# A change to a kernel

A Trainium2 kernel in raw Bass. Each change is traced through the code before it is run; then its result is given, and at the end why.

## The inputs

From the reference program:

~~~python
kernel_name = 'mk_xattn_ffn_d1_seqx_r4_7cec41'
~~~

The reference program's inputs, by name, type and shape:

~~~text
x: float32 [32, 256, 256]
ctx_1024: float32 [32, 77, 256]
mask_BxS2_bk0: bool [32, 77]
L0_xattn_ln_x_g: float32 [256]
L0_xattn_ln_x_b: float32 [256]
L0_xattn_ln_l_g: float32 [256]
L0_xattn_ln_l_b: float32 [256]
L0_xattn_q_gamma: float32 [64]
L0_xattn_k_gamma: float32 [64]
L0_xattn_W_q: float32 [256, 256]
L0_xattn_W_kv: float32 [256, 512]
L0_xattn_W_out: float32 [256, 256]
L0_xattn_b_out: float32 [256]
L0_ffn_gate_weight: float32 [8, 256]
L0_ffn_gate_bias: float32 [8]
L0_ffn_up_weights: float32 [8, 128, 256]
L0_ffn_down_weights: float32 [8, 256, 128]
L0_ffn_shared_up_weight: float32 [512, 256]
L0_ffn_shared_down_weight: float32 [256, 512]
~~~

## The kernel

This version passes the check below. Parts that the changes do not touch are left out, as marked.

~~~python
from contextlib import ExitStack
from itertools import accumulate
import concourse.bass as bass
from concourse import mybir
F32 = mybir.dt.float32
F32R = mybir.dt.float32r
BF16 = mybir.dt.bfloat16
I32 = mybir.dt.int32
U32 = mybir.dt.uint32
U8 = mybir.dt.uint8
ALU = mybir.AluOpType
ACT = mybir.ActivationFunctionType
# ... lines 13 to 15 left out
MASKED = 3.0e38
# ... lines 17 to 24 stand in the diff
    B, S, D = x.shape
    C = ctx_in.shape[1]
    P = 128
    DH = q_gamma.shape[0]
    H = D // DH
    T = S // P
    FT = D // P
    KEYS = S + C
# ... lines 33 to 35 left out
    E = gate_t.shape[1]
# ... lines 37 to 44 left out
    SPARSE = sum(SEGMENTS)
    GROUPS = SPARSE // 2
    ROWS = S
    CAP = max(SEGMENTS) * S
    ends = list(accumulate(SEGMENTS))
    segment_of = [s for s, n in enumerate(SEGMENTS) for _ in range(n)]
    tile_counts = [(n * S * TOP_K + E * (ROWS - 1)) // ROWS for n in SEGMENTS]
    tile_base = [0] + list(accumulate(tile_counts))
    TILES = tile_base[-1]
    NT = max(tile_counts)
    REGION = CAP + ROWS
# ... lines 56 to 77 stand in the diff
    combined = [c for b in range(B) for c in gather_in[b]] + late
    turn = {c: k for k, c in enumerate(combined)}
    assert sorted(combined) == list(range(SPARSE))
    pairs_of = [2 if f < SPARSE else PAIRS for f in range(B)]
    pairs_to = [0] + list(accumulate(pairs_of))
    downs_to = [0] + list(accumulate(1 if f < SPARSE else E + 1 for f in range(B)))
    accs_to = [0] + list(accumulate(1 if f < SPARSE else ACC for f in range(B)))
    def job(f):
        return f // 2 if f < SPARSE else GROUPS + f - SPARSE
    xs = [nc.dram_tensor(f"xs_{i}", (SEG_ROWS, D), F32) for i in range(len(SEGMENTS))]
    ys = [nc.dram_tensor(f"ys_{i}", (tile_counts[i] * ROWS, D), F32) for i in range(len(SEGMENTS))]
# ... lines 89 to 92 left out
    with ExitStack() as stack:
        def sb(name, shape, dt=F32):
            return stack.enter_context(nc.sbuf_tensor(name, shape, dt))
        def sem(name):
            return stack.enter_context(nc.semaphore(name))
        ident = sb("ident", [P, P])
# ... lines 99 to 108 left out
        stage = sb("stage", [P, 8 * 4 * D])
# ... lines 110 to 117 stand in the diff
        x1 = stage[:, 28 * D:32 * D].rearrange("p (r t d) -> p r t d", r=2, t=T)
# ... lines 119 to 205 left out
        place = sb("place", [P, 2 * T, E])
        pick_w = sb("pick_w", [P, GROUPS, 2 * T * TOP_K])
        pick_row = sb("pick_row", [P, 2, 2 * T * TOP_K], U32)
# ... lines 209 to 218 left out
        tile_at = sb("tile_at", [1, TILES], I32)
        pad_at = sb("pad_at", [1, len(SEGMENTS), E], I32)
        tile_e = sb("tile_e", [1, TILES], I32)
# ... lines 222 to 228 stand in the diff
        relu2 = sb("relu2", [P, 2, 2 * S])
        HID_RING = 3
        hid_hi = sb("hid_hi", [P, HID_RING, 2 * S], F32R)
        hid_lo = sb("hid_lo", [P, HID_RING, 2 * S], F32R)
# ... lines 233 to 235 left out
        up_ps = stack.enter_context(nc.psum_tensor("up_ps", [P, 2, 512], F32))
        down_ps = stack.enter_context(nc.psum_tensor("down_ps", [P, 2, 512], F32))
        weights_in, up_in, down_in = sem("weights_in"), sem("up_in"), sem("down_in")
        vectors_in = sem("vectors_in")
        x_loaded, c_loaded, mask_loaded = sem("x_loaded"), sem("c_loaded"), sem("mask_loaded")
# ... lines 241 to 250 stand in the diff
        xt_ps, tile_up_ps, tile_down_ps, place_ps = sem("xt_ps"), sem("tile_up_ps"), sem("tile_down_ps"), sem("place_ps")
        xt_hi_done, xt_lo_done, y_done = sem("xt_hi_done"), sem("xt_lo_done"), sem("y_done")
        tile_relu_done, tile_relu2_done = sem("tile_relu_done"), sem("tile_relu2_done")
        tile_hi_done, tile_lo_done = sem("tile_hi_done"), sem("tile_lo_done")
        sel_done, hot_step, pick_w_done, place_step, pick_row_done = (sem("sel_done"), sem("hot_step"), sem("pick_w_done"),
                                                                      sem("place_step"), sem("pick_row_done"))
        table_step, sum_step, sum_done, row_step = sem("table_step"), sem("sum_step"), sem("sum_done"), sem("row_step")
# ... lines 258 to 286 left out
        TABLE_STEPS = 12
        READ = TOP_K * T * DMA
        SPREAD = 2 * READ
# ... lines 290 to 292 left out
        def tile_segment(n):
            return max(i for i in range(len(SEGMENTS)) if tile_base[i] <= n)
        def placing(b):
            g = (b - 3) // 2
            return g if b % 2 == 1 and 0 <= g < GROUPS else None
# ... lines 298 to 301 left out
        def _(sp):
# ... lines 303 to 310 left out
            def store(f):
                if f < SPARSE:
                    sp.wait_ge(acc_done, accs_to[f + 1])
                    sp.dma_start(base_d[f].rearrange("(t p) d -> p t d", p=P), acc[:]).then_inc(base_stored, DMA)
                else:
                    sp.wait_ge(acc_done, accs_to[f + 1])
                    sp.dma_start(out[f].rearrange("(t p) d -> p t d", p=P), acc[:]).then_inc(stored, DMA)
            def keep_weights():
                sp.wait_ge(w_hi_done, 3)
                sp.wait_ge(w_lo_done, 3)
                for half, (up, down) in enumerate(((up_hi, down_hi), (up_lo, down_lo))):
                    for k in range(FT):
                        cols = slice(half * D + k * P, half * D + (k + 1) * P)
                        sp.dma_start(up_d[:, :, cols].rearrange("e p c -> p e c"),
                                     up[:, k, FS * P:F * P].rearrange("p (e c) -> p e c", e=E).bitcast(F32)
                                     ).then_inc(scratch_in, DMA)
                    sp.dma_start(down_d[:, :, half * D:(half + 1) * D].rearrange("e p n -> p e n"),
                                 down[:, FS:F, :].bitcast(F32)).then_inc(scratch_in, DMA)
            def clear_spare():
# ... lines 330 to 332 left out
                for seg in range(len(SEGMENTS)):
                    for i in range(SPARE):
                        row = E * REGION + i * ROWS
                        sp.dma_start(xs[seg][row:row + ROWS, :].rearrange("(p t) d -> p t d", t=T), zero).then_inc(zero_in, DMA)
            def pad(seg):
                sp.wait_ge(table_step, (seg + 1) * TABLE_STEPS)
                sp.wait_ge(zero_in, (1 + len(SEGMENTS) * SPARE) * DMA)
# ... lines 340 to 382 stand in the diff
                if use > 0:
                    sp.wait_ge(sum_stored[ring], use * DMA)
                sp.dma_start(summed[:, ring, :, :], base_d[c].rearrange("(t p) d -> p t d", p=P)).then_inc(base_in[ring], DMA)
            def store_sum(c):
                ring, use = row_sem(c)
                sp.wait_ge(sum_done, turn[c] + 1)
# ... lines 389 to 397 left out
            def step(b, experts, following):
                if following and b > 0:
# ... lines 400 to 402 left out
                if b == 2:
# ... lines 404 to 424 stand in the diff
                sp.wait_ge(sum_stored[ring], len(combined[ring::2]) * DMA)
        @block.tensor
        def _(pe):
            def split_product(out_ap, stationary, moving, first, last):
                (s_hi, s_lo), (m_hi, m_lo) = stationary, moving
                nc.tensor.matmul(out_ap, s_hi, m_hi, start=first, stop=False)
                nc.tensor.matmul(out_ap, s_hi, m_lo, start=False, stop=False)
# ... lines 432 to 451 stand in the diff
                    pe.wait_ge(q_lo_done, b)
                for ft in range(FT):
                    up_bank_free(ft)
                    for t in range(T):
                        nc.tensor.transpose(up_ps[:, ft, t * P:(t + 1) * P], x_hat[:, t, ft * P:(ft + 1) * P], ident[:])
                    nc.tensor.transpose(up_ps[:, ft, S:KEYS], c_hat[:, ft * P:(ft + 1) * P],
                                        ident[0:C, 0:C]).then_inc(lnt_ps, 1)
# ... lines 459 to 558 left out
            def project_out(b, t, following):
                if following:
                    pe.wait_ge(ln_full_done, (b + 2) * FT)
                else:
                    up_bank_free(1)
                pe.wait_ge(at_hi_done, b * T + t + 1)
                pe.wait_ge(at_lo_done, b * T + t + 1)
                for k in range(FT):
                    cols = slice(t * P, (t + 1) * P)
                    last = split_product(up_ps[:, 1, t * D:(t + 1) * D], (at_hi[:, k, cols], at_lo[:, k, cols]),
                                         (w_hi[:, k, 3 * D:4 * D], w_lo[:, k, 3 * D:4 * D]), k == 0, k == FT - 1)
                if t == T - 1:
                    last.then_inc(out_ps, 1)
# ... lines 572 to 589 left out
            def up(b, p, first, following=True):
                if first and p == 0:
                    pe.wait_ge(w_lo_done, 3)
                if p == 0:
                    pe.wait_ge(x2_hi_done, (b + 1) * FT)
                    pe.wait_ge(x2_lo_done, (b + 1) * FT)
                    if following:
                        pe.wait_ge(q_lo_done, b + 2)
                up_bank_free(p % 2)
                pairs_read[p % 2] = pairs_to[b] + p + 1
                for j in range(2):
                    for k in range(FT):
                        cols = slice((2 * p + j) * P, (2 * p + j + 1) * P)
                        last = split_product(up_ps[:, p % 2, j * S:(j + 1) * S], (up_hi[:, k, cols], up_lo[:, k, cols]),
                                             (x2_hi[:, k, :], x2_lo[:, k, :]), k == 0, k == FT - 1)
                last.then_inc(up_done, 1)
# ... lines 606 to 609 left out
            def down_shared(b, t):
                if t == 0:
                    pe.wait_ge(hid_hi_done, pairs_to[b] + SP_PAIRS)
                    pe.wait_ge(hid_lo_done, pairs_to[b] + SP_PAIRS)
                    down_bank_free(0)
                for f in range(FS):
                    last = split_product(down_ps[:, 0, t * D:(t + 1) * D], hidden(f, t),
                                         (down_hi[:, f, :], down_lo[:, f, :]), f == 0, f == FS - 1)
                if t == T - 1:
                    last.then_inc(down_done, 1)
                    acc_read[0] = accs_to[b] + 1
# ... lines 621 to 631 left out
            def place_tokens(g):
# ... lines 633 to 636 left out
                for q in range(2 * T):
                    n = 2 * T - q
                    last = nc.tensor.matmul(attn_ps[:, 3, 64 + (q + 1) * E:64 + (2 * T + 1) * E], ones[:],
                                            sel[:, q, :].unsqueeze(1).to_broadcast([P, n, E]),
# ... lines 641 to 665 stand in the diff
                pe.wait_ge(tile_lo_done, n + 1)
                down_bank_free(0)
                for t in range(T):
                    rows = slice(t * P, (t + 1) * P)
# ... lines 670 to 683 stand in the diff
                f, f_first = (b - 1, isinstance(b, int) and b == 1)
                dense = experts and f >= SPARSE
# ... lines 686 to 737 stand in the diff
                transpose_probs(b, 7)
# ... lines 739 to 760 stand in the diff
            pe.wait_ge(w_lo_done, 1)
# ... lines 762 to 766 left out
            up(B - 1, 0, False, False)
            router(B - 1)
# ... lines 769 to 782 left out
        def _(act):
# ... lines 784 to 821 left out
            def softmax(b, u, first):
                act.wait_ge(neg_max_done, b * T + u // H + 1)
                if not first:
                    act.wait_ge(row_inv_done, b * T)
                nc.scalar.activation(masked[:, u, :], masked[:, u, :], ACT.Exp, bias=neg_max[:, u:u + 1],
                                     scale=q_scale[:, u:u + 1], accum_out=row_sum[:, u:u + 1]).then_inc(prob_done, 1)
# ... lines 828 to 839 left out
            def attn_high(b, t, first):
# ... lines 841 to 844 left out
                nc.scalar.activation(at_hi[:, :, cols], attn[:, :, cols], ACT.Copy).then_inc(at_hi_done, 1)
            def x2_high(b, first):
                if not first:
                    act.wait_ge(up_done, pairs_to[b])
                for ft, bank in enumerate((attn_ps[:, 3, 0:S], up_ps[:, 1, 0:S])):
                    act.wait_ge(x2t_ps, b * FT + ft + 1)
                    nc.scalar.activation(x2_hi[:, ft, :], bank, ACT.Copy).then_inc(x2_hi_done, 1)
# ... lines 852 to 858 left out
            def hidden(b, p, first):
                k = pairs_to[b] + p
                act.wait_ge(up_done, k + 1)
                nc.scalar.activation(relu_sb[:, p % 2, :], up_ps[:, p % 2, :], ACT.Relu).then_inc(relu_done, 1)
# ... lines 863 to 865 left out
                    act.wait_ge(hid_lo_done, k - 1)
# ... lines 867 to 896 stand in the diff
                f, f_first = b - 1, isinstance(b, int) and b == 1
                dense = experts and f >= SPARSE
                if first:
# ... lines 900 to 905 stand in the diff
                    act.wait_ge(down_in, DMA)
                    split_hi(2, down_hi[:], down_stage)
                if experts:
# ... lines 909 to 954 stand in the diff
# ... lines 955 to 967 left out
        def _(dve):
# ... lines 969 to 1256 left out
            def find_rows(seg):
# ... lines 1258 to 1260 left out
                for g in range((ends[seg] - SEGMENTS[seg]) // 2, ends[seg] // 2):
# ... lines 1262 to 1266 left out
                    dve.wait_ge(jump_done, seg + 1)
# ... lines 1268 to 1272 left out
                    nc.vector.tensor_tensor(pick_from[:, g, :], row, shift[:], ALU.add).then_inc(pick_from_done, 1)
            def xt_low(n):
                dve.wait_ge(xt_hi_done, n + 1)
                nc.vector.tensor_tensor(xt_lo[:], down_ps[:, 1, :].rearrange("p (k s) -> p k s", k=FT), xt_hi[:],
                                        ALU.subtract).then_inc(xt_lo_done, 1)
            def tile_high(n):
                dve.wait_ge(tile_relu2_done, n + 1)
# ... lines 1280 to 1290 stand in the diff
                g, q = c // 2, c % 2 * T
# ... lines 1292 to 1294 left out
                for j in range(TOP_K):
                    for t in range(T):
                        if j > 0:
                            dve.wait_ge(sum_step, turn[c] * T + t + 1)
                        last = nc.vector.scalar_tensor_tensor(
# ... lines 1300 to 1305 left out
            def hidden_high(b, p):
                dve.wait_ge(relu2_done, pairs_to[b] + p + 1)
                if b <= SPARSE:
                    used = {0: 0, 1: 0, 2: 0, 3: 1, 4: 1, 5: 3}[p]
                else:
                    used = {0: -4, 1: -2, 2: 0, 3: 1, 4: 1, 5: 3}[p]
                if downs_to[b] + used > 0:
                    dve.wait_ge(down_done, downs_to[b] + used)
                nc.vector.tensor_copy(hid_hi[:, p % HID_RING, :], relu2[:, p % 2, :]).then_inc(hid_hi_done, 1)
            def add_shared(b):
                dve.wait_ge(down_done, downs_to[b] + 1)
                if b == 0:
                    dve.wait_ge(zero_in, (1 + len(SEGMENTS) * SPARE) * DMA)
                if b > 0:
                    dve.wait_ge(base_stored, min(b, SPARSE) * DMA)
                if b > SPARSE:
                    dve.wait_ge(stored, (b - SPARSE) * DMA)
                nc.vector.tensor_tensor(acc[:], down_ps[:, 0, :].rearrange("p (t d) -> p t d", d=D), x1[:, b % 2, :, :],
                                        ALU.add).then_inc(acc_done, 1)
# ... lines 1325 to 1333 left out
            def split_lo(dst, src, hi):
                nc.vector.tensor_tensor(dst, src, hi, ALU.subtract).then_inc(w_lo_done, 1)
            def step(b, experts, following):
                first = isinstance(b, int) and b == 0
                f, f_first = b - 1, isinstance(b, int) and b == 1
                dense = experts and f >= SPARSE
                group = experts and not dense and f % 2 == 1
                def high(p):
                    if dense:
                        hidden_high(f, p)
                def add(e):
                    if dense:
                        add_expert(f, e)
                def routing(*levels):
                    if dense or group:
# ... lines 1349 to 1357 stand in the diff
                if first:
                    dve.wait_ge(w_hi_done, 2)
                    split_lo(up_lo[:], up_stage, up_hi[:])
                    dve.wait_ge(w_hi_done, 3)
# ... lines 1362 to 1414 stand in the diff
                    ln_high(b + 1, False)
                if b - 1 in ends:
# ... lines 1417 to 1429 stand in the diff
                if following:
# ... lines 1431 to 1443 stand in the diff
            last.then_inc(head_sel_done, 1)
            for j in range(TOP_K):
# ... lines 1446 to 1484 left out
        def _(pool):
# ... lines 1486 to 1519 left out
            def hidden_low(b, p):
                pool.wait_ge(hid_hi_done, pairs_to[b] + p + 1)
                nc.gpsimd.tensor_tensor(hid_lo[:, p % HID_RING, :], relu2[:, p % 2, :], hid_hi[:, p % HID_RING, :],
                                        ALU.subtract).then_inc(hid_lo_done, 1)
# ... lines 1524 to 1543 stand in the diff
                seg = segment_of[c]
# ... lines 1545 to 1552 stand in the diff
                        pool.indirect_dma_start(yg[:, ring, j, t, :], None, ys[seg][:, :],
                                                bass.IndirectOffsetOnAxis(pick_from[:, g, col:col + 1], 0)
                                                ).then_inc(gathered[ring], DMA)
            def step(b, experts, following):
                first = isinstance(b, int) and b == 0
                f = b - 1
                dense = experts and f >= SPARSE
# ... lines 1560 to 1595 stand in the diff
                rows = slice(h * DH, (h + 1) * DH)
# ... lines 1597 to 1602 left out
            nc.gpsimd.memset(mask_row[:, 0:S], 0.0)
# ... lines 1604 to 1641 left out
def kernel(x, ctx_1024, mask_BxS2_bk0, L0_xattn_ln_x_g, L0_xattn_ln_x_b, L0_xattn_ln_l_g, L0_xattn_ln_l_b,
# ... lines 1643 to 1649 left out
    up, down = np.asarray(L0_ffn_up_weights), np.asarray(L0_ffn_down_weights)
    experts, inner, dim = up.shape
# ... lines 1652 to 1660 left out
    for name, a in zip(_INS, given):
        a = np.ascontiguousarray(a)
        arrays[f"in_{name}"] = a
        args.append(nc.dram_tensor(f"in_{name}", a.shape, mybir.dt.from_np(a.dtype), kind="ExternalInput").ap())
# ... lines 1665 to 1668 left out
~~~

## The check

Each version is built for the chip and then run in the instruction-level simulator with its race detector on. The run must end, and the outputs must be finite and agree with the reference within bounds. A version can fail by a data race, a semaphore race, a deadlock, NaN or inf, wrong values, a read of memory that it has not written, or a refusal by the build. The simulator fills memory that was never written with NaN and refuses most reads of bytes that still belong to an earlier tile.

## Change 1, to the kernel above

~~~diff
--- before.py
+++ after.py
@@ -17,8 +17,9 @@
 ROUTED_SCALE = 2.5
 DMA = 16
 TOP_K = 2
-SEGMENTS = (4, 10, 8, 4)
-SLOT_STEPS = ((6, 16), (16, 24), (24, 28), (28, 30))
+SEGMENTS = (4, 8, 8)
+TILE_SITES = ((59, 131), (131, 203), (203, 256))
+SITES = 9
 GATHERS = 2
 def build(nc, x, ctx_in, mask, g_x, b_x, g_l, b_l, q_gamma, k_gamma, w_q, w_kv, w_out, b_out,
           gate_t, gate_bias, up_t, down_t, out):
@@ -56,22 +57,23 @@
     SPARE = E - 1
     SEG_ROWS = E * REGION + SPARE * ROWS
     assert all(n % 2 == 0 for n in SEGMENTS) and SPARSE < B
-    slots_in = {b: [] for b in range(B)}
-    for seg, (start, stop) in enumerate(SLOT_STEPS):
-        first_tile, m = tile_base[seg], tile_counts[seg]
-        assert start >= ends[seg] + 2
-        for k in range(m + 2):
-            b = start + k * (stop - start) // (m + 2)
-            slots_in[b].append(tuple(first_tile + k - lag if 0 <= k - lag < m else None for lag in (2, 1, 0)))
-    PLACES = (1, 2, 0, 4, 3, 5, 6, 7)
-    def slots_at(b, place):
-        n = len(slots_in[b])
-        places = sorted(PLACES[i % len(PLACES)] for i in range(n))
-        return [slot for slot, at in zip(slots_in[b], places) if at == place]
+    tile_at_site = {(b, s): [] for b in range(B) for s in range(SITES)}
+    last_step = []
+    for seg, (start, stop) in enumerate(TILE_SITES):
+        m = tile_counts[seg]
+        assert start >= SITES * (ends[seg] + 2) + 5 and 2 * m <= stop - start
+        for k in range(m):
+            at = start + k * (stop - start) // m
+            for lag, what in ((4, "down"), (2, "up"), (0, "turn")):
+                tile_at_site[divmod(at + lag, SITES)].append((what, tile_base[seg] + k))
+        last_step.append((at + 4) // SITES)
+    order = {"down": 0, "up": 1, "turn": 2}
+    for pieces in tile_at_site.values():
+        pieces.sort(key=lambda piece: order[piece[0]])
     gather_in, queue = {}, []
     for b in range(B):
-        for seg, (start, stop) in enumerate(SLOT_STEPS):
-            if stop == b:
+        for seg, (start, stop) in enumerate(TILE_SITES):
+            if last_step[seg] + 1 == b:
                 queue += range(ends[seg] - SEGMENTS[seg], ends[seg])
         gather_in[b], queue = queue[:GATHERS], queue[GATHERS:]
     late = queue
@@ -110,8 +112,8 @@
         w_stage = stage[:, 0:8 * D].rearrange("p (k n) -> p k n", k=FT)
         up_stage = stage[:, 8 * D:20 * D].rearrange("p (k n) -> p k n", k=FT)
         down_stage = stage[:, 20 * D:32 * D].rearrange("p (f n) -> p f n", f=F)
-        xg = stage[:, 0:4 * D].rearrange("p (r t d) -> p r t d", r=2, t=T)
-        y_sb = stage[:, 4 * D:8 * D].rearrange("p (r n) -> p r n", r=2)
+        xg = stage[:, 0:6 * D].rearrange("p (r t d) -> p r t d", r=3, t=T)
+        y_sb = stage[:, 6 * D:8 * D].rearrange("p (r n) -> p r n", r=1)
         yg = stage[:, 8 * D:16 * D].rearrange("p (r j t d) -> p r j t d", r=2, j=TOP_K, t=T)
         summed = stage[:, 16 * D:20 * D].rearrange("p (r t d) -> p r t d", r=2, t=T)
         x2_hat = stage[:, 20 * D:28 * D].rearrange("p (r t d) -> p r t d", r=4, t=T)
@@ -222,7 +224,7 @@
         up_w = sb("up_w", [P, 2, 2 * D], F32R)
         down_w = sb("down_w", [P, 3, 2 * D], F32R)
         xt_hi, xt_lo = sb("xt_hi", [P, FT, S], F32R), sb("xt_lo", [P, FT, S], F32R)
-        tile_relu = sb("tile_relu", [P, 2, S])
+        tile_relu = sb("tile_relu", [P, S])
         tile_relu2 = sb("tile_relu2", [P, S])
         tile_hi, tile_lo = sb("tile_hi", [P, S], F32R), sb("tile_lo", [P, S], F32R)
         relu_sb = sb("relu_sb", [P, 2, 2 * S])
@@ -241,10 +243,10 @@
         stored = sem("stored")
         scratch_in, base_stored, scattered = sem("scratch_in"), sem("base_stored"), sem("scattered")
         zero_tile, zero_in, padded = sem("zero_tile"), sem("zero_in"), sem("padded")
-        xg_in = [sem(f"xg_in_{i}") for i in range(2)]
+        xg_in = [sem(f"xg_in_{i}") for i in range(3)]
         up_w_in = [sem(f"up_w_in_{i}") for i in range(2)]
         down_w_in = [sem(f"down_w_in_{i}") for i in range(3)]
-        y_stored = [sem(f"y_stored_{i}") for i in range(2)]
+        y_stored = sem("y_stored")
         base_in = [sem(f"base_in_{i}") for i in range(2)]
         gathered = [sem(f"gathered_{i}") for i in range(2)]
         sum_stored = [sem(f"sum_stored_{i}") for i in range(2)]
@@ -340,43 +342,62 @@
                 for e in range(E):
                     row = sp.value_load(pad_at[0:1, seg, e:e + 1], min_val=0, max_val=SEG_ROWS - ROWS)
                     sp.dma_start(xs[seg][bass.ds(row, ROWS), :], zero_d[:, :]).then_inc(padded, DMA)
-            def load_tile(n):
-                seg = tile_segment(n)
-                if n == tile_base[seg]:
-                    sp.wait_ge(table_step, (seg + 1) * TABLE_STEPS)
-                    sp.wait_ge(scattered, ends[seg] // 2 * SPREAD)
-                    sp.wait_ge(scratch_in, 6 * DMA)
-                    sp.wait_ge(padded, (seg + 1) * E * DMA)
+            def load_rows(n):
                 row = sp.value_load(tile_at[0:1, n:n + 1], min_val=0, max_val=SEG_ROWS - ROWS)
+                if n >= 3:
+                    sp.wait_ge(xt_ps, n - 2)
+                sp.dma_start(xg[:, n % 3, :, :],
+                             xs[tile_segment(n)][bass.ds(row, ROWS), :].rearrange("(p t) d -> p t d", t=T)
+                             ).then_inc(xg_in[n % 3], DMA)
+            def load_up(n):
                 expert = sp.value_load(tile_e[0:1, n:n + 1], min_val=0, max_val=E - 1)
-                if n >= 2:
-                    sp.wait_ge(xt_ps, n - 1)
-                sp.dma_start(xg[:, n % 2, :, :], xs[seg][bass.ds(row, ROWS), :].rearrange("(p t) d -> p t d", t=T)
-                             ).then_inc(xg_in[n % 2], DMA)
                 if n >= 2:
                     sp.wait_ge(tile_up_ps, n - 1)
                 sp.dma_start(up_w[:, n % 2, :].bitcast(F32), up_d[bass.ds(expert, 1), :, :].rearrange("a p n -> (a p) n")
                              ).then_inc(up_w_in[n % 2], DMA)
+            def load_down(n):
+                expert = sp.value_load(tile_e[0:1, n:n + 1], min_val=0, max_val=E - 1)
                 if n >= 3:
                     sp.wait_ge(tile_down_ps, n - 2)
                 sp.dma_start(down_w[:, n % 3, :].bitcast(F32),
                              down_d[bass.ds(expert, 1), :, :].rearrange("a p n -> (a p) n")
                              ).then_inc(down_w_in[n % 3], DMA)
+            def begin_segment(seg):
+                n = tile_base[seg]
+                sp.wait_ge(table_step, (seg + 1) * TABLE_STEPS)
+                sp.wait_ge(scattered, ends[seg] // 2 * SPREAD)
+                sp.wait_ge(scratch_in, 6 * DMA)
+                sp.wait_ge(padded, (seg + 1) * E * DMA)
+                load_rows(n)
+                load_up(n)
+                load_rows(n + 1)
+                load_down(n)
+                load_up(n + 1)
+                load_rows(n + 2)
+                load_down(n + 1)
+                load_down(n + 2)
             def store_tile(n):
                 seg = tile_segment(n)
                 row = (n - tile_base[seg]) * ROWS
                 sp.wait_ge(y_done, n + 1)
-                sp.dma_start(ys[seg][row:row + ROWS, :].rearrange("(p t) d -> p (t d)", t=T), y_sb[:, n % 2, :]
-                             ).then_inc(y_stored[n % 2], DMA)
-            def tiles(b, lo, hi):
-                for at in range(lo, hi):
-                    for d, u, n in slots_at(b, at):
-                        if n is not None and n in tile_base:
-                            load_tile(n)
-                        if n is not None and n + 1 not in tile_base:
-                            load_tile(n + 1)
-                        if d is not None:
-                            store_tile(d)
+                sp.dma_start(ys[seg][row:row + ROWS, :].rearrange("(p t) d -> p (t d)", t=T), y_sb[:, 0, :]
+                             ).then_inc(y_stored, DMA)
+            def following_tile(n, ahead):
+                return n + ahead < TILES and tile_segment(n + ahead) == tile_segment(n)
+            def tiles(b, site):
+                for seg, (start, stop) in enumerate(TILE_SITES):
+                    if divmod(start - 2, SITES) == (b, site):
+                        begin_segment(seg)
+                for what, n in tile_at_site[b, site]:
+                    if what == "down":
+                        store_tile(n)
+                        if following_tile(n, 3):
+                            load_down(n + 3)
+                    elif what == "up":
+                        if following_tile(n, 2):
+                            load_up(n + 2)
+                    elif following_tile(n, 3):
+                        load_rows(n + 3)
             def load_base(c):
                 ring, use = row_sem(c)
                 sp.wait_ge(base_stored, (c + 1) * DMA)
@@ -404,21 +425,26 @@
                     keep_weights()
                 if b - 2 in ends:
                     pad(ends.index(b - 2))
-                tiles(b, 0, 4)
+                for site in range(4):
+                    tiles(b, site)
+                if experts and b - 1 < SPARSE:
+                    store(b - 1)
+                if b - 2 >= SPARSE:
+                    store(b - 2)
                 if b > 0:
                     for c in gather_in[b - 1]:
                         store_sum(c)
                 for c in gather_in[b]:
                     load_base(c)
-                tiles(b, 4, 8)
-                if experts:
-                    store(b - 1)
+                for site in range(4, SITES):
+                    tiles(b, site)
             steps(step)
             for c in gather_in[B - 1]:
                 store_sum(c)
             for c in late:
                 load_base(c)
                 store_sum(c)
+            store(B - 2)
             store(B - 1)
             sp.wait_ge(stored, (B - SPARSE) * DMA)
             for ring in range(2):
@@ -432,20 +458,19 @@
                 return nc.tensor.matmul(out_ap, s_lo, m_hi, start=False, stop=last)
             acc_read = [0, 0]
             pairs_read = [0, 0]
-            tiles_read = [0, 0]
-            issued = {"xt": 0, "y": 0}
+            issued = {"turn": 0, "up": 0, "down": 0}
             def up_bank_free(bank):
                 if pairs_read[bank]:
                     pe.wait_ge(relu_done, pairs_read[bank])
-                if tiles_read[bank]:
-                    pe.wait_ge(tile_relu_done, tiles_read[bank])
             def down_bank_free(bank):
                 if acc_read[bank]:
                     pe.wait_ge(acc_done, acc_read[bank])
-                if bank == 0 and issued["y"]:
-                    pe.wait_ge(y_done, issued["y"])
-                if bank == 1 and issued["xt"]:
-                    pe.wait_ge(xt_lo_done, issued["xt"])
+                if bank == 0 and issued["down"]:
+                    pe.wait_ge(y_done, issued["down"])
+                if bank == 1 and issued["turn"]:
+                    pe.wait_ge(xt_lo_done, issued["turn"])
+                if bank == 1 and issued["up"]:
+                    pe.wait_ge(tile_relu_done, issued["up"])
             def transpose_ln(b, experts):
                 pe.wait_ge(x_hat_done, b + 1)
                 if not (isinstance(b, int) and b == 0) and not experts:
@@ -641,25 +666,25 @@
                                             start=False, stop=q == 2 * T - 1)
                 last.then_inc(place_ps, 1)
             def tile_transpose(n):
-                pe.wait_ge(xg_in[n % 2], (n // 2 + 1) * DMA)
+                pe.wait_ge(xg_in[n % 3], (n // 3 + 1) * DMA)
                 down_bank_free(1)
                 for k in range(FT):
                     for t in range(T):
                         last = nc.tensor.transpose(down_ps[:, 1, k * S + t * P:k * S + (t + 1) * P],
-                                                   xg[:, n % 2, t, k * P:(k + 1) * P], ident[:])
+                                                   xg[:, n % 3, t, k * P:(k + 1) * P], ident[:])
                 last.then_inc(xt_ps, 1)
-                issued["xt"] = n + 1
+                issued["turn"] = n + 1
             def tile_up(n):
                 pe.wait_ge(up_w_in[n % 2], (n // 2 + 1) * DMA)
                 pe.wait_ge(xt_hi_done, n + 1)
                 pe.wait_ge(xt_lo_done, n + 1)
-                up_bank_free(n % 2)
+                down_bank_free(1)
                 for k in range(FT):
-                    last = split_product(up_ps[:, n % 2, 0:S],
+                    last = split_product(down_ps[:, 1, 0:S],
                                          (up_w[:, n % 2, k * P:(k + 1) * P], up_w[:, n % 2, D + k * P:D + (k + 1) * P]),
                                          (xt_hi[:, k, :], xt_lo[:, k, :]), k == 0, k == FT - 1)
                 last.then_inc(tile_up_ps, 1)
-                tiles_read[n % 2] = n + 1
+                issued["up"] = n + 1
             def tile_down(n):
                 pe.wait_ge(down_w_in[n % 3], (n // 3 + 1) * DMA)
                 pe.wait_ge(tile_hi_done, n + 1)
@@ -670,14 +695,14 @@
                     last = split_product(down_ps[:, 0, t * D:(t + 1) * D], (tile_hi[:, rows], tile_lo[:, rows]),
                                          (down_w[:, n % 3, 0:D], down_w[:, n % 3, D:2 * D]), True, True)
                 last.then_inc(tile_down_ps, 1)
-                issued["y"] = n + 1
-            def tiles(b, at):
-                for d, u, n in slots_at(b, at):
-                    if d is not None:
-                        tile_down(d)
-                    if u is not None:
-                        tile_up(u)
-                    if n is not None:
+                issued["down"] = n + 1
+            def tiles(b, site):
+                for what, n in tile_at_site[b, site]:
+                    if what == "down":
+                        tile_down(n)
+                    elif what == "up":
+                        tile_up(n)
+                    else:
                         tile_transpose(n)
             def step(b, experts, following):
                 first = isinstance(b, int) and b == 0
@@ -686,52 +711,54 @@
                 transpose_k(b)
                 sum_q_squares(b, first)
                 if experts:
+                    tiles(b, 0)
                     up(f, 0, f_first)
-                    up(f, 1, f_first)
                     if placing(b) is not None:
                         place_tokens(placing(b))
                     router(f)
                 score_pair(b, 0, experts)
+                if experts:
+                    up(f, 1, f_first)
+                score_pair(b, 1, experts)
+                tiles(b, 1)
                 if dense:
                     up(f, 2, False)
-                tiles(b, 0)
-                score_pair(b, 1, experts)
-                tiles(b, 1)
                 score_pair(b, 2, experts)
                 if dense:
                     down_shared(f, 0)
                     down_shared(f, 1)
+                score_pair(b, 3, experts)
                 tiles(b, 2)
-                score_pair(b, 3, experts)
-                tiles(b, 3)
                 transpose_probs(b, 0)
                 if dense:
                     up(f, 3, False)
                 transpose_probs(b, 1)
-                tiles(b, 4)
                 if dense:
                     down_expert(f, 0)
                 transpose_probs(b, 2)
+                tiles(b, 3)
                 if dense:
                     up(f, 4, False)
                 probs_times_v(b, 0)
                 transpose_probs(b, 3)
-                tiles(b, 5)
                 if dense:
                     down_expert(f, 1)
+                elif experts:
+                    down_shared(f, 0)
+                    down_shared(f, 1)
                 transpose_probs(b, 4)
                 if dense:
                     down_expert(f, 2)
                 probs_times_v(b, 1)
-                tiles(b, 6)
+                tiles(b, 4)
                 transpose_probs(b, 5)
                 if dense:
                     up(f, 5, False)
                     down_expert(f, 3)
-                tiles(b, 7)
                 if following:
                     transpose_ln(b + 1, experts)
                 probs_times_v(b, 2)
+                tiles(b, 5)
                 transpose_probs(b, 6)
                 if dense:
                     down_expert(f, 4)
@@ -739,22 +766,21 @@
                 if dense:
                     down_expert(f, 5)
                 spread_inverse(b, following)
+                tiles(b, 6)
                 probs_times_v(b, 3)
                 if following:
                     project_kv(b + 1, 1)
                 project_out(b, 0, following)
+                project_out(b, 1, following)
+                tiles(b, 7)
                 if following:
                     project_kv(b + 1, 2)
-                project_out(b, 1, following)
-                if following:
                     project_kv(b + 1, 0)
                     project_q(b + 1)
+                tiles(b, 8)
                 if dense:
                     down_expert(f, 6)
                     down_expert(f, 7)
-                elif experts:
-                    down_shared(f, 0)
-                    down_shared(f, 1)
                 transpose_x2(b)
             pe.wait_ge(consts, 1)
             transpose_ln(0, False)
@@ -867,30 +893,32 @@
                 nc.scalar.activation(relu2[:, p % 2, :], relu_sb[:, p % 2, :], ACT.Square).then_inc(relu2_done, 1)
             def y_out(n):
                 act.wait_ge(tile_down_ps, n + 1)
-                if n >= 2:
-                    act.wait_ge(y_stored[n % 2], n // 2 * DMA)
-                nc.scalar.activation(y_sb[:, n % 2, :], down_ps[:, 0, :], ACT.Copy).then_inc(y_done, 1)
+                if n >= 1:
+                    act.wait_ge(y_stored, n * DMA)
+                nc.scalar.activation(y_sb[:, 0, :], down_ps[:, 0, :], ACT.Copy).then_inc(y_done, 1)
             def tile_hidden(n):
                 act.wait_ge(tile_up_ps, n + 1)
-                nc.scalar.activation(tile_relu[:, n % 2, :], up_ps[:, n % 2, 0:S], ACT.Relu).then_inc(tile_relu_done, 1)
+                if n > 0:
+                    act.wait_ge(tile_relu2_done, n)
+                nc.scalar.activation(tile_relu[:], down_ps[:, 1, 0:S], ACT.Relu).then_inc(tile_relu_done, 1)
                 act.wait_ge(tile_relu_done, n + 1)
                 if n > 0:
                     act.wait_ge(tile_hi_done, n)
                     act.wait_ge(tile_lo_done, n)
-                nc.scalar.activation(tile_relu2[:], tile_relu[:, n % 2, :], ACT.Square).then_inc(tile_relu2_done, 1)
+                nc.scalar.activation(tile_relu2[:], tile_relu[:], ACT.Square).then_inc(tile_relu2_done, 1)
             def xt_high(n):
                 act.wait_ge(xt_ps, n + 1)
                 if n > 0:
                     act.wait_ge(tile_up_ps, n)
                 nc.scalar.activation(xt_hi[:], down_ps[:, 1, :].rearrange("p (k s) -> p k s", k=FT),
                                      ACT.Copy).then_inc(xt_hi_done, 1)
-            def tiles(b, at):
-                for d, u, n in slots_at(b, at):
-                    if d is not None:
-                        y_out(d)
-                    if u is not None:
-                        tile_hidden(u)
-                    if n is not None:
+            def tiles(b, site):
+                for what, n in tile_at_site[b, site]:
+                    if what == "down":
+                        y_out(n)
+                    elif what == "up":
+                        tile_hidden(n)
+                    else:
                         xt_high(n)
             def step(b, experts, following):
                 first = isinstance(b, int) and b == 0
@@ -900,6 +928,7 @@
                     act.wait_ge(up_in, DMA)
                     split_hi(1, up_hi[:], up_stage)
                 k_high(b, first)
+                tiles(b, 0)
                 if experts:
                     hidden(f, 0, f_first)
                 if first:
@@ -909,46 +938,48 @@
                     hidden(f, 1, f_first)
                 if experts and (dense or f % 2 == 1):
                     router_exp(f)
+                tiles(b, 1)
                 if dense:
                     hidden(f, 2, False)
-                tiles(b, 0)
-                for u in range(4):
-                    softmax(b, u, first)
-                tiles(b, 1)
+                softmax(b, 0, first)
+                softmax(b, 1, first)
                 tiles(b, 2)
-                tiles(b, 3)
+                softmax(b, 2, first)
                 pt_out(b, 0, first)
+                softmax(b, 3, first)
                 if dense:
                     hidden(f, 3, False)
                 pt_out(b, 1, first)
+                tiles(b, 3)
                 softmax(b, 4, first)
-                tiles(b, 4)
                 pt_out(b, 2, first)
                 softmax(b, 5, first)
                 if dense:
                     hidden(f, 4, False)
                 pt_out(b, 3, first)
-                tiles(b, 5)
                 softmax(b, 6, first)
                 pt_out(b, 4, first)
+                tiles(b, 4)
                 softmax(b, 7, first)
-                tiles(b, 6)
                 pt_out(b, 5, first)
                 if dense:
                     hidden(f, 5, False)
-                tiles(b, 7)
                 if following:
                     ln_full(b + 1, False)
+                tiles(b, 5)
                 pt_out(b, 6, first)
                 pt_out(b, 7, first)
                 inverse_out(b, first)
+                tiles(b, 6)
                 attn_high(b, 0, first)
                 attn_high(b, 1, first)
+                tiles(b, 7)
                 if following:
                     for part in range(2):
                         k_squares(b + 1, part, False)
                         v_out(b + 1, part, False)
                     q_out(b + 1, False)
+                tiles(b, 8)
                 x2_high(b, first)
             act.wait_ge(weights_in, 4 * DMA)
             nc.scalar.activation(gate_parts[:, :, 0:E], gate_stage[:], ACT.Copy)
@@ -1280,11 +1311,11 @@
                 if n > 0:
                     dve.wait_ge(tile_down_ps, n)
                 nc.vector.tensor_copy(tile_hi[:], tile_relu2[:]).then_inc(tile_hi_done, 1)
-            def tiles(b, at):
-                for d, u, n in slots_at(b, at):
-                    if u is not None:
-                        tile_high(u)
-                    if n is not None:
+            def tiles(b, site):
+                for what, n in tile_at_site[b, site]:
+                    if what == "up":
+                        tile_high(n)
+                    elif what == "turn":
                         xt_low(n)
             def combine(c):
                 ring, use = row_sem(c)
@@ -1349,9 +1380,9 @@
                         route(f, *levels)
                 k_low(b, 0)
                 k_low(b, 1)
+                tiles(b, 0)
                 if experts:
                     hidden_high(f, 0)
-                    hidden_high(f, 1)
                     route(f, 0)
                 if placing(b) is not None:
                     place_rows(placing(b))
@@ -1362,53 +1393,55 @@
                     split_lo(down_lo[:], down_stage, down_hi[:])
                 mask_scores(b, 0, first)
                 mask_scores(b, 1, first)
-                routing(1, 2, 3, 4, 5, 6)
+                if experts:
+                    hidden_high(f, 1)
                 mask_scores(b, 2, first)
                 mask_scores(b, 3, first)
-                routing(7)
                 negate_max(b, 0)
-                tiles(b, 0)
-                routing(8)
                 tiles(b, 1)
+                routing(1, 2, 3, 4)
                 high(2)
-                routing(9, 10)
                 mask_scores(b, 4, first)
                 mask_scores(b, 5, first)
                 if dense:
                     add_shared(f)
-                tiles(b, 2)
-                routing(11, 12)
-                routing(13)
+                routing(5, 6)
                 mask_scores(b, 6, first)
                 mask_scores(b, 7, first)
-                routing(14)
                 negate_max(b, 1)
-                tiles(b, 3)
-                if b > 0:
-                    for c in gather_in[b - 1]:
-                        combine(c)
-                routing(15, 16)
+                tiles(b, 2)
+                routing(7, 8, 9, 10)
                 if following:
                     layer_norm1(b + 1, False)
-                routing(17)
-                tiles(b, 4)
+                routing(11, 12, 13)
+                if not dense:
+                    tiles(b, 3)
                 high(3)
-                routing(18)
+                routing(14, 15, 16, 17, 18)
+                if experts and not dense:
+                    add_shared(f)
                 if group:
                     choose(f // 2)
                 invert_sums(b, 0)
                 add(0)
+                if dense:
+                    tiles(b, 3)
                 widen_inverse(b, 0, first)
                 if following:
                     normalize1(b + 1, False)
-                tiles(b, 5)
+                if not dense:
+                    tiles(b, 4)
                 add(1)
                 high(4)
                 add(2)
-                tiles(b, 6)
+                if dense:
+                    tiles(b, 4)
+                if b > 0:
+                    for c in gather_in[b - 1]:
+                        combine(c)
                 high(5)
                 add(3)
-                tiles(b, 7)
+                tiles(b, 5)
                 invert_sums(b, 1)
                 widen_inverse(b, 1, first)
                 if following:
@@ -1417,13 +1450,15 @@
                     tile_table(ends.index(b - 1))
                     find_rows(ends.index(b - 1))
                 add(4)
+                add(5)
+                tiles(b, 6)
                 attn_out(b, first)
-                add(5)
                 attn_low(b, 0)
                 attn_low(b, 1)
                 if following:
                     k_norms(b + 1, 0, False)
                 layer_norm2(b, first)
+                tiles(b, 7)
                 if following:
                     k_norms(b + 1, 1, False)
                 normalize2(b, first)
@@ -1431,13 +1466,12 @@
                     k_normalize(b + 1, 0, False)
                     k_normalize(b + 1, 1, False)
                     q_low(b + 1)
+                tiles(b, 8)
                 x2_low(b)
                 add(6)
                 if following:
                     q_norms(b + 1, False)
                 add(7)
-                if experts and not dense:
-                    add_shared(f)
             for h in range(2):
                 for block_head in range(2):
                     last = nc.vector.memset(head_sel[h * DH:(h + 1) * DH, block_head:block_head + 1], float(h == block_head))
@@ -1524,20 +1558,20 @@
             def tile_low(n):
                 pool.wait_ge(tile_hi_done, n + 1)
                 nc.gpsimd.tensor_tensor(tile_lo[:], tile_relu2[:], tile_hi[:], ALU.subtract).then_inc(tile_lo_done, 1)
-            def tiles(b, at):
-                for d, u, n in slots_at(b, at):
-                    if u is not None:
-                        tile_low(u)
-            def scatter(g):
-                pool.wait_ge(pick_row_done, g + 1)
-                if g > 0:
-                    pool.wait_ge(scattered, g * SPREAD)
-                for q in range(2 * T):
-                    for j in range(TOP_K):
-                        col = q * TOP_K + j
-                        pool.indirect_dma_start(xs[segment_of[2 * g]][:, :],
-                                                bass.IndirectOffsetOnAxis(pick_row[:, g % 2, col:col + 1], 0),
-                                                x2_hat[:, (2 * g + q // T) % 4, q % T, :], None).then_inc(scattered, DMA)
+            def tiles(b, site):
+                for what, n in tile_at_site[b, site]:
+                    if what == "up":
+                        tile_low(n)
+            def scatter(g, q):
+                if q == 0:
+                    pool.wait_ge(pick_row_done, g + 1)
+                    if g > 0:
+                        pool.wait_ge(scattered, g * SPREAD)
+                for j in range(TOP_K):
+                    col = q * TOP_K + j
+                    pool.indirect_dma_start(xs[segment_of[2 * g]][:, :],
+                                            bass.IndirectOffsetOnAxis(pick_row[:, g % 2, col:col + 1], 0),
+                                            x2_hat[:, (2 * g + q // T) % 4, q % T, :], None).then_inc(scattered, DMA)
             def gather(c):
                 ring, use = row_sem(c)
                 g, q = c // 2, c % 2 * T
@@ -1545,8 +1579,7 @@
                 if use > 0:
                     pool.wait_ge(sum_done, turn[c] - 1)
                 pool.wait_ge(pick_from_done, g + 1)
-                for i in range(2):
-                    pool.wait_ge(y_stored[i], (tile_base[seg + 1] + 1 - i) // 2 * DMA)
+                pool.wait_ge(y_stored, tile_base[seg + 1] * DMA)
                 for j in range(TOP_K):
                     for t in range(T):
                         col = (q + t) * TOP_K + j
@@ -1560,36 +1593,43 @@
                 def low(p):
                     if dense:
                         hidden_low(f, p)
+                def scatter_part(q):
+                    if placing(b) is not None:
+                        scatter(placing(b), q)
                 q_scales(b, first)
+                tiles(b, 0)
+                if experts:
+                    hidden_low(f, 0)
                 residual(b, first)
                 if experts:
-                    hidden_low(f, 0)
                     hidden_low(f, 1)
-                if placing(b) is not None:
-                    scatter(placing(b))
-                tiles(b, 0)
+                scatter_part(0)
+                low(2)
                 tiles(b, 1)
-                low(2)
                 tiles(b, 2)
-                tiles(b, 3)
+                scatter_part(1)
                 if following:
                     rstd_first(b + 1, False)
+                tiles(b, 3)
+                low(3)
+                scatter_part(2)
+                low(4)
                 tiles(b, 4)
-                low(3)
+                low(5)
                 tiles(b, 5)
-                low(4)
-                tiles(b, 6)
-                low(5)
-                tiles(b, 7)
                 if following:
                     ln_low(b + 1)
+                scatter_part(3)
                 for c in gather_in[b]:
                     gather(c)
+                tiles(b, 6)
                 if following:
                     k_scales(b + 1, 0, False)
+                tiles(b, 7)
                 rstd_second(b, first)
                 if following:
                     k_scales(b + 1, 1, False)
+                tiles(b, 8)
             for dst, src in ((ln_g[:, 0, :], g_l), (ln_g[:, 1, :], g_x), (ln_b[:, 0, :], b_l), (ln_b[:, 1, :], b_x)):
                 pool.dma_start(dst, src).then_inc(vectors_in, DMA)
             for h in range(2):
~~~

### Trace

1. Hunks in order.
- Constants: SEGMENTS (4,8,8), TILE_SITES, SITES = 9. SPARSE falls from 26 to 20.
- Schedule: `tile_at_site`, `last_step` and `gather_in` are rebuilt.
- Stage: xg becomes a ring of 3 and y_sb a ring of 1. `tile_relu` becomes single.
- Semaphores: xg_in ×3, one y_stored.
- SP: the loads are split, `begin_segment` is added, and the `store` calls move.
- PE: tile up moves from up_ps to down_ps bank 1. The sites and the shared downs of sparse steps move.
- ACT: y_out, tile_hidden, softmax order, sites.
- DVE: sites, routing levels, combine and add_shared positions.
- Pool: tile_low, scatter in four parts, gather wait.

2. Sizes. The up_ps slots of 2*S in 512 columns agree with S = 256, T = 2. `down_stage` covers 12*D, so F = 12. The dense step runs experts 0..7, so E = 8. tile_counts: n=4 gives (2048+2040)//256 = 15, and n=8 gives (4096+2040)//256 = 23. tile_base is [0, 15, 38, 61]. Asserts: 59 >= 9*6+5 = 59, 131 >= 9*14+5 = 131, 203 >= 9*22+5 = 203; 30 <= 72, 46 <= 72, 46 <= 53. All hold.

3. Stage views. xg takes 0:6D, which is 3*2*D. y_sb takes 6D:8D as [1, 2D]. yg begins at 8D. They are disjoint and within the old 0:8D area.

4. Does the ring of 3 for xg overwrite live rows? `load_rows(n)` waits `xt_ps >= n - 2`, so tile n-3 has been transposed. PE waits `xg_in[n % 3]` at (n//3+1)*16. The ring is exact.

5. Is y_sb with one slot safe? `y_out(n)` waits `y_stored >= n*DMA`, and `store_tile(n)` waits `y_done >= n+1`. Only one store is in flight, so the shared semaphore cannot be filled by a later DMA. Gather waits `tile_base[seg + 1] * DMA`, which is every store through segment `seg`.

6. Bank 1 of down_ps now holds both the transposed tile and the up result. `down_bank_free(1)` waits acc_done, `xt_lo_done >= issued["turn"]` and `tile_relu_done >= issued["up"]`. xt_lo follows xt_hi, so both readers are finished. With spacing at least 2 (53/23 = 2.3), turn n+1 never precedes up n, and at equal sites the sort puts down, up, turn. tile_relu is covered by `tile_relu2_done >= n`.

7. SP's look-ahead at a segment start, segment 1. `divmod(129, 9)` = (14, 3). `load_down(17)` waits `tile_down_ps >= 15`, which is tile 14. That tile turns at 59 + 14*72//15 = 126, so its down is at 130 = (14, 4). SP therefore waits for a later site. Does the path to it need SP? f = 13 is sparse. DVE's `add_shared(13)` waits `base_stored >= 13*16`, and `store(12)` ran in step 13. `y_out(13)` needs y_stored up to tile 12, already issued. No later SP instruction appears among these waits, so this one resolves.

8. Segment 0 has no earlier tile, so its waits are only on the table, scatters, scratch and padding. Scatter g=1 runs at step 5 and the begin is at 57 = (6, 3).

9. Segment 2: start - 2 = 201, and `divmod(201, 9)` = (22, 3). Here n = 38. The last tile of segment 1 is 37, k = 22: at = 131 + 22*72//23 = 131 + 68 = 199 = (22, 1). Its up is at 201 = (22, 3), its down at 203 = (22, 5). `begin_segment(2)` ends with `load_down(40)`, which does `sp.wait_ge(tile_down_ps, n - 2)`, i.e. >= 38. Only `tile_down(37)` supplies that. What does it need, and does that need SP?

10. `tile_down(37)` waits `tile_hi_done >= 38`, given by `tile_high(37)` on DVE at site (22, 3). In step 22, f = 21 >= SPARSE = 20, so the step is dense, and DVE calls `tiles(b, 3)` after `add(0)`. `if dense: add_shared(f)` stands far earlier, just after `mask_scores(b, 5, first)`.

11. `add_shared(21)` runs `if b > SPARSE: dve.wait_ge(stored, (b - SPARSE) * DMA)`, so stored >= 16. Who increments stored? Only `store(f)` with f >= SPARSE, and the first is `store(20)`. Where is it issued? `if experts and b - 1 < SPARSE: store(b - 1)` skips it at step 21, because 20 < 20 is false. `if b - 2 >= SPARSE: store(b - 2)` reaches it at b = 22 and not before. In that step it stands after `for site in range(4): tiles(b, site)`, whose site 3 contains `begin_segment(2)`.

12. Cycle: SP sits in `load_down(40)` until tile_down_ps reaches 38. PE's tile_down(37) waits for tile_hi_done 38. DVE cannot issue tile_high(37) while it waits in add_shared(21) for stored 16. store(20) is behind SP's wait in SP's own stream. DVE is in-order, so tile_high cannot pass. Could an earlier store count? Sparse stores increment `base_stored`, not `stored`. Could tile_down_ps get an increment elsewhere? The printed code has one, in tile_down. The cycle is closed for every timing.

13. Does an instruction before that wait break the loop? `load_up(39)` waits tile_up_ps >= 38 from PE site 3. It can only hold SP sooner. The removed code issued `store(b - 1)` in step b for every f; the dense half is now a step late, which creates this edge.

14. Remaining places. The sparse `add_shared` moved after routing, and PE's `down_shared` for sparse f moved earlier, before `transpose_probs(b, 4)`. They pair by `down_done >= downs_to[b] + 1`. Gather for segment 0 begins at step 15, since last_step[0] = 130//9 = 14, and its combine is in step 16. The split scatter keeps the pick_row wait at q == 0 and the same column formula. The waits in the score and prob helpers are left out and are not judged.

15. Weighing. The rings, bank 1 sharing and y_sb close on explicit waits. The step 22 cycle among SP, PE and DVE is certain from printed lines and depends on no schedule. No earlier data race was found. The forecast is a hang in step 22, with SP held in `begin_segment(2)` and DVE in `add_shared(21)`.

Verdict before the run: it deadlocks (chance of passing: 4 in 100).

### Result

The version deadlocked.

~~~text
DeadlockException: Deadlock detected!
simulate(): machine quiescent with 10 timeline(s) still parked — deadlock:
  Core 0: ACT waits for PE, PE waits for DVE, DVE waits for SP, SP waits for ACT.
  Core 0: ACT is stuck at I-18125 (EventSemaphore, just before kernel.py:898): tile_down_ps (Sem131) is 36 and must be >= 37. PE I-10631 (Matmult, kernel.py:458) would add 1, but comes 6 instructions after I-10625, where PE is stuck; 24 more instructions would add to it.
  Core 0: PE is stuck at I-10625 (EventSemaphore, just before kernel.py:456): acc_done (Sem211) is 37 and must be >= 38. DVE I-23766 (TensorTensor, kernel.py:1354) would add 1, but DVE is stuck at it; 186 more instructions would add to it.
  Core 0: DVE is stuck at I-23766 (TensorTensor, kernel.py:1354): stored (Sem107) is 0 and must be >= 16. SP I-2539 (DMACopy, kernel.py:319) would add 16, but comes 43 instructions after I-2413, where SP is stuck; 11 more instructions would add to it.
  Core 0: SP is stuck at I-2413 (DMACopy, kernel.py:383): y_done (Sem135) is 36 and must be >= 37. ACT I-18126 (Activation, kernel.py:898) would add 1, but comes 1 instruction after I-18125, where ACT is stuck; 24 more instructions would ad
~~~

## Trying a fix

Step 11 found it: SP's `stored` increment (0, needed 16) is `store(20)`. SP stops sooner than step 12 says: `store_tile(36)`, site (22, 2), `y_done` 37; PE's `acc_done` 38 needs `add_shared(21)`. Storing before the sites frees DVE; the tail's `store(B - 2)` is likely equally late.

~~~diff
--- before.py
+++ after.py
@@ -426,10 +426,10 @@
                 if b - 2 in ends:
                     pad(ends.index(b - 2))
+                if b - 2 >= SPARSE:
+                    store(b - 2)
                 for site in range(4):
                     tiles(b, site)
                 if experts and b - 1 < SPARSE:
                     store(b - 1)
-                if b - 2 >= SPARSE:
-                    store(b - 2)
                 if b > 0:
                     for c in gather_in[b - 1]:
@@ -440,4 +440,5 @@
                     tiles(b, site)
             steps(step)
+            store(B - 2)
             for c in gather_in[B - 1]:
                 store_sum(c)
@@ -445,5 +446,4 @@
                 load_base(c)
                 store_sum(c)
-            store(B - 2)
             store(B - 1)
             sp.wait_ge(stored, (B - SPARSE) * DMA)
~~~

`store(20)` needs only `acc_done` 37, which the message shows reached, so the store that gives `add_shared(21)` its 16 is issued before SP enters any tile wait of step 22. Later dense steps repeat this: the previous step's last add needs loads already issued. The tail gets the same order. The remaining risk is a fault in the unreached steps, such as the left-out end of DVE's stream; passing is likely. Chance of passing: 79 in 100.

The patched version passed the check.

The run confirms that the two moves together let every wait resolve with outputs in bounds; it is simulator evidence, as the patched version was not run on a chip. The patch cures the printed cycle. In SP's stream the wait for the previous dense step's last add (`acc_done`) now stands before sites 0 to 3. The tail move guesses at left-out DVE lines, and no run tested it alone.

## Why change 1 failed

One stream's blocked wait holds everything behind it, so a store that another engine waits for must precede any wait that can be met only after that engine passes its own wait; the rule comes from the code's in-order streams. Before the change `store(b - 1)` ended step b, ahead of step b+1's tile sites. A chip would hang too: the four waits form a cycle whatever the timing, and the Trainium skill's page "Debugging Trainium Hangs" names unsatisfiable semaphore waits as a usual cause.

The trace in hindsight. The forecast of a deadlock in step 22 was right. Step 11 decided it, and the result bears out DVE waiting in `add_shared(21)`.

Two steps put SP's stop too late. Step 12 says "SP sits in `load_down(40)`" and step 15 says "SP held in `begin_segment(2)`". SP stops earlier, in `store_tile(36)`: tile 36 has k = 21, turns at 131 + 21*72//23 = 196, and its down falls at 200 = (22, 2). The edge from PE to DVE is `acc_done` inside `tile_down(36)`, not `tile_hi_done` for `tile_down(37)`. Step 15's "cycle among SP, PE and DVE" leaves out ACT: SP waits for `y_done` from `y_out(36)`, which waits for `tile_down_ps` from PE.

The trace did not look at the tail's `store(B - 2)`, which the patched version moves as well.

To carry over. When an instruction that another engine waits for is moved later in its stream, list every wait now ahead of it, and check whether any needs, directly or through other engines, work that the waiting engine does only after that wait.
